# A change to a kernel

A Trainium2 kernel in raw Bass. Each change is traced through the code before it is run; then its result is given, and at the end why.

## The inputs

From the reference program:

~~~python
kernel_name = 'mk_seq_postln_d1_jaxref_r4_5de41b'
~~~

The reference program's inputs, by name, type and shape:

~~~text
L0_attn_embedded: float32 [8, 512, 256]
L0_attn_Wq: float32 [256, 256]
L0_attn_bq: float32 [256]
L0_attn_Wk: float32 [256, 256]
L0_attn_bk: float32 [256]
L0_attn_Wv: float32 [256, 256]
L0_attn_bv: float32 [256]
L0_attn_gamma: float32 [256]
L0_attn_beta: float32 [256]
L0_ffn_w1_w: float32 [1024, 256]
L0_ffn_w1_s: float32 [1024]
L0_ffn_w2_w: float32 [1024, 256]
L0_ffn_w2_s: float32 [1024]
L0_ffn_h1_w: float32 [1024, 1024]
L0_ffn_h1_s: float32 [1024]
L0_ffn_h2_w: float32 [1024, 1024]
L0_ffn_h2_s: float32 [1024]
L0_ffn_w3_w: float32 [256, 1024]
L0_ffn_w3_s: float32 [256]
~~~

## The kernel

This version passes the check below. Parts that the changes do not touch are left out, as marked.

~~~python
from contextlib import ExitStack
import concourse.bass as bass
from concourse import mybir
F32 = mybir.dt.float32
F32R = mybir.dt.float32r
I32 = mybir.dt.int32
ALU = mybir.AluOpType
ACT = mybir.ActivationFunctionType
AX = mybir.AxisListType
P = 128
B, S, D = 8, 512, 256
H, HD = 16, 16
DH = 1024
QT = S // P
DT = D // P
HT = DH // P
QUAD = 4
NQUAD = H // QUAD
SPLIT = 4 * HD
ROWS = SPLIT + 2
VW = HD + 1
VX = 288
EPS = 1e-5
PIECE = 1024
BEHIND = 2
STAGES = 6
SCALE = 1.0 / float(S) ** 0.5
RSQRT_SEED = float(0x5F3759DF)
TINY = 1e-30
NEWTON = 3
STEPS = NQUAD * QT
RING = 4
LAG = 2
X_AT = 5
MAXES = H * QT // 2
SAFE_SQUARES = 1e34
PAIRS = 2 * H
UNITS = H
X2_CUT = 3 * P
KB = 1024
def build_program(nc, x, xT, wqT, wkT, wvT, bqk, bv, gamma, beta, w1T, w2T, h1T, h2T, scales,
                  w3T, s3, ident, out):
    base = (nc.sbuf_base + 63) // 64 * 64
    top = [base]
    def place(name, shape, dt, at=None):
        size = 4
        for n in shape[1:]:
            size *= n
        where = top[0] if at is None else at
        if at is None:
            top[0] += (size + 31) // 32 * 32
        return nc.alloc_sbuf_tensor_at(name, shape, dt, offset=where)
    def both(name, shape, at=None):
        rounded = place(name, shape, F32R, at)
        return rounded, rounded[:].bitcast(F32)
    W1 = place("w1", [P, DT, DH], F32R)
# ... lines 57 to 60 left out
    WQ = place("wq", [P, DT, D], F32)
    WK = place("wk", [P, DT, D], F32)
    WV = place("wv", [P, DT, D], F32)
    A = top[0]
    hidA_hi, hidA_hif = both("hidA_hi", [P, HT, S])
    hidA_full = place("hidA_full", [P, HT, S], F32, top[0])
    hidA_lo, hidA_lof = both("hidA_lo", [P, HT, S])
    Z = place("z", [P, QT, D], F32, A)
    XB = place("x_plus_beta", [P, QT, D], F32, A + 4 * KB)
    PM = place("diag_probs", [P, 2, QUAD, P], F32, A + 24 * KB)
    QKlo, QKlo_f = both("qk_lo", [P, 2 * DT, S], A + 8 * KB)
    QKf = place("qk_full", [P, 2 * DT, S], F32, A + 16 * KB)
    QKhi, QKhi_f = both("qk_hi", [P, 2 * DT, S], A + 24 * KB)
    C = top[0]
    hidC_hi, hidC_hif = both("hidC_hi", [P, HT, S])
    hidC_full = place("hidC_full", [P, HT, S], F32, top[0])
    hidC_lo, hidC_lof = both("hidC_lo", [P, HT, S])
    X2hi, X2hif = both("x2T_hi", [P, DT, S], C)
    X2lo, X2lof = both("x2T_lo", [P, DT, S], C + 4 * KB)
    SIL = place("gate", [P, 2, S], F32, C + 8 * KB)
    PT = place("probsT", [P, RING, QUAD, S], F32, C)
    SQ = place("qk_squares", [P, 2 * DT, S], F32, C + 24 * KB)
    RAW = [place(f"raw_weights{n}", [P, PIECE], F32, at) for n, at in enumerate(
        (C, C + 4 * KB, C + 8 * KB, C + 12 * KB, A, A + 4 * KB))]
    ABS = place("raw_weights_lost", [P, 2, PIECE], F32, C + 16 * KB)
    XT = place("xT_sb", [P, DT, S], F32)
    ZB = place("z_blocks", [P, HD, 2 * HD], F32)
    ST, ST_f = both("stacks", [P, 2, QUAD, 2, S])
    VXT = place("v_ones", [P, QT, VX], F32)
    X = place("x_tok", [P, QT, D], F32)
    Vm = place("v_negative", [P, QT, D], F32, top[0])
    T1 = place("scaled_y", [P, QT, D], F32, top[0])
    OUT = place("out_tok", [P, QT, D], F32)
    GAM = place("gamma_b", [P, D], F32)
    BET = place("beta_b", [P, D], F32)
    BV = place("bv_b", [P, D], F32)
    S3 = place("s3_b", [P, D], F32)
    ID = place("ident_sb", [P, P], F32)
    MASK = place("mask", [P, P], F32)
    ONE = place("ones_col", [P, 32], F32)
    WB = place("w_chunk", [P, 2, S], F32)
    BQK = place("bqk", [P, 2 * DT], F32)
    SC = place("scales", [P, 4, HT], F32)
    NEGM = place("neg_max", [P, 2, P], F32)
    MROW, MROW_f = both("max_rows", [MAXES, 2, 2, P])
    QSUM = place("qk_square_sums", [P, 2 * DT], F32)
    QSUM1 = place("qk_square_sum", [P, 1], F32)
    TABLE = place("table_loads", [P, 2], F32)
    GRANT = place("guard_skipped", [P, STEPS + 1], F32)
    REC = place("rec", [P, HD], F32)
    STAT = place("stats", [P, QT, 6], F32)
    MV = place("mean_var", [P, QT, 2], F32)
    NV = place("neg_half_var", [P, QT], F32)
    NY = place("rstd", [P, QT], F32)
    NY_i = NY[:].bitcast(I32)
    NT = place("newton_tmp", [P, QT], F32)
    LOST = place("lost", [P, 32], F32)
    LOST1 = place("lost_row", [P, 1], F32)
    ONESF = place("ones_f", [P, 1], F32)
    FLAG = place("inexact", [1, 1], I32)
    UNBOUNDED = place("scores_unbounded", [1, 1], I32)
    assert top[0] <= nc.sbuf_usable_end, top[0] - nc.sbuf_usable_end
    qk_rows = nc.dram_tensor("qk_rows", [4, D, 2, S], F32, kind="Internal").ap()
    max_rows = nc.dram_tensor("max_rows_d", [2, H * QT * P], F32, kind="Internal").ap()
    with ExitStack() as ctx:
        PS = ctx.enter_context(nc.psum_tensor("PS", [P, 8, 512], F32))
        def sem(name):
            return ctx.enter_context(nc.semaphore(name))
        consts_in, qk_w_in, v_w_in, bqk_in = sem("consts_in"), sem("qk_w_in"), sem("v_w_in"), sem("bqk_in")
        piece_in = [sem(f"piece_in{n}") for n in range(STAGES)]
        xT_in, x_in = sem("xT_in"), sem("x_in")
        stack_in = [sem("stack_in0"), sem("stack_in1")]
        chunk_in = [sem("chunk_in0"), sem("chunk_in1")]
        rows_stored, max_stored, out_stored = sem("rows_stored"), sem("max_stored"), sem("out_stored")
        consts_set, masks_set = sem("consts_set"), sem("masks_set")
        w_rounded, lost, lost_summed = sem("w_rounded"), sem("lost"), sem("lost_summed")
        lost_row_summed, lost_all_summed = sem("lost_row_summed"), sem("lost_all_summed")
        flag_set = sem("flag_set")
        qk_proj, v_proj = sem("qk_proj"), sem("v_proj")
        qk_biased = sem("qk_biased")
        qk_split = sem("qk_split")
        squared, squares_summed = sem("squared"), sem("squares_summed")
        range_known = sem("range_known")
        v_taken, v_step, v_ready = sem("v_taken"), sem("v_step"), sem("v_ready")
        scored = sem("scored")
        maxed = sem("maxed")
        max_turned = sem("max_turned")
        max_hi_done, max_split = sem("max_hi_done"), sem("max_split")
# ... lines 149 to 165 left out
        def per_batch(body):
            for b in range(B):
                body(b, b == 0, b == B - 1)
        def after(engine, s, b, n, count):
            value = n * b + count
            if value > 0:
                engine.wait_ge(s, value)
        LOADS_S, LOADS_T = 32, 32
        IN_PER_BATCH = 2 * LOADS_S + 2 * LOADS_T
        def after_stack(engine, b, group, transposed):
            had = (2 * LOADS_S + (group // 2) * LOADS_T + LOADS_T) if transposed else (group // 2 + 1) * LOADS_S
            after(engine, stack_in[group % 2], b, IN_PER_BATCH, had)
        def step(layer, m, k):
            return ((layer - 2) * HT + m) * HT + k
        UNIT_AT = {2 + 7 * u + 2 * (u // (UNITS // 2)): u for u in range(UNITS)}
        TURN_AT = {58: 0, 116: 1}
        def bank1(m, which):
            return 4 + (2 * m + 2 + which) % 4
        def bank23(m):
            return 4 + (m + 2) % 4
        def bank_qk(n):
            return (6, 7, 0, 1)[n]
        START_BANKS = (0, 4)
        CHUNKS = 2 * HT + 2 * 2 * HT + QT * 4
        def x2_part(part):
            if part == 0:
                return PS[:, 4:4 + DT, 0:X2_CUT], slice(0, X2_CUT)
            return PS[:, 6, 0:DT * P].rearrange("p (c s) -> p c s", c=DT), slice(X2_CUT, S)
        PIECES = [(src, w, k, PIECE // w.shape[2])
                  for src, w in ((w1T, W1), (w2T, W2), (h1T, G1), (h2T, G2), (w3T, W3))
                  for k in range(0, w.shape[1], PIECE // w.shape[2])]
        N_CONSTS = 6
        @block.sync
        def _(sp):
# ... lines 200 to 207 left out
            def load_stacks(b, group, transposed):
                n, back = 2 * H, 2 * QUAD * (group - 1)
                if group >= 2:
                    if transposed:
                        after(sp, scoredT, b, n, back)
                    else:
                        after(sp, scored, b, UNITS, back // 2)
                elif transposed:
                    after(sp, scored, b, UNITS, back // 2 + UNITS)
                else:
                    after(sp, scoredT, b, n, back)
                if group == 0 and not transposed:
                    after(sp, rows_stored, b, 8 * 16, 8 * 16)
                rows = qk_rows.rearrange("r (d h) a s -> (r d) h a s", d=HD)
                if not transposed:
                    for side in range(2):
                        heads = group * QUAD + 2 * side
                        sp.dma_start(ST_f[side * SPLIT:(side + 1) * SPLIT, group % 2, :, 0, :],
                                     rows[:, heads:heads + 2, :, :].rearrange("p h a s -> p (h a) s")).then_inc(
                                         stack_in[group % 2], 16)
                else:
                    sp.dma_start(ST_f[0:SPLIT, group % 2, :, :, :],
                                 rows[:, group * QUAD:(group + 1) * QUAD, :, :]).then_inc(stack_in[group % 2], 16)
                    if group % 2 == 0:
                        after(sp, max_stored, b, 32, 16 * (group // 2 + 1))
                    sp.dma_start(ST_f[SPLIT:ROWS, group % 2, :, 0, :],
                                 max_rows[:, group * QUAD * S:(group + 1) * QUAD * S].rearrange(
                                     "r (h s) -> r h s", h=QUAD)).then_inc(stack_in[group % 2], 16)
            def store_rows(b):
                for part, done, products in ((QKhi_f, qk_biased, ((0, 1), (0, 2))), (QKlo_f, qk_split, ((2, 3), (1, 3)))):
                    for a in range(2):
                        after(sp, done, b, 2 * DT, (a + 1) * DT)
                        for r in products[a]:
                            sp.dma_start(qk_rows[r, :, a, :].rearrange("(t p) s -> p t s", p=P),
                                         part[:, a * DT:(a + 1) * DT, :]).then_inc(rows_stored, 16)
            def chunks(b, first, count, source):
                for c in range(first, first + count):
                    after(sp, chunk_used, b, CHUNKS, c - 1)
                    src, shape = source(c - first)
                    sp.dma_start(WB[:, c % 2, 0:shape[0] * shape[1]].rearrange("p (k m) -> p k m", m=shape[1]),
                                 src).then_inc(chunk_in[c % 2], 16)
            def store_max(b, half):
                after(sp, max_split, b, 2, half + 1)
                sp.dma_start(max_rows[:, half * MAXES * P:(half + 1) * MAXES * P].rearrange("r (q p) -> q r p", p=P),
                             MROW_f[:, half, :, :]).then_inc(max_stored, 16)
            def start_attention(b):
                store_max(b, 0)
                load_stacks(b, 0, True)
                store_max(b, 1)
            def feed_forward(b, last, general):
                def hidden(src, m):
                    return lambda c: (src.rearrange("(k p) m -> p k m", p=P)[:, 4 * c:4 * c + 4, m * P:(m + 1) * P], (4, P))
                def head_group(g):
                    if not last:
                        load_stacks(b + 1, g, False)
# ... lines 263 to 287 left out
                    c0 += 4
            store_rows(0)
            for g in range(NQUAD):
                load_stacks(0, g, False)
            start_attention(0)
            def attention(b, first, last):
                if not last:
                    after(sp, v_proj, b, QT, QT)
                    sp.dma_start(XT[:], xT[(b + 1) * D:(b + 2) * D, :].rearrange("(t p) s -> p t s", p=P)).then_inc(xT_in, 16)
                load_stacks(b, 1, True)
                load_stacks(b, 2, True)
                after(sp, out_ready, b, QT, 0)
                sp.dma_start(X[:], x[b * S:(b + 1) * S, :].rearrange("(t p) d -> p t d", p=P)).then_inc(x_in, 16)
                if not first:
                    sp.dma_start(out[(b - 1) * S:b * S, :].rearrange("(t p) d -> p t d", p=P), OUT[:]).then_inc(out_stored, 16)
                load_stacks(b, 3, True)
                if not last:
                    store_rows(b + 1)
            def from_first_feed_forward(general):
                def body(b, first, last):
                    if not first:
                        attention(b, first, last)
                    feed_forward(b, last, general)
                per_batch(body)
            attention(0, True, False)
            sp.wait_ge(flag_set, 1)
            inexact = sp.value_load(FLAG[0:1, 0:1], min_val=0, max_val=1)
            with sp.If(inexact):
                from_first_feed_forward(True)
            with sp.Else():
                from_first_feed_forward(False)
# ... lines 319 to 322 left out
            sp.wait_ge(max_stored, 2 * 16 * B)
        @block.gpsimd
        def _(pool):
            nc.gpsimd.memset(MASK[:], 1.0).then_inc(masks_set, 1)
            nc.gpsimd.memset(ONE[:], 0.0).then_inc(masks_set, 1)
            pool.wait_ge(masks_set, 2)
            nc.gpsimd.affine_select(out=MASK[:], in_=MASK[:], compare_op=ALU.is_ge, fill=0.0, base=0,
                                    pattern=[[-1, P]], channel_multiplier=1).then_inc(masks_set, 1)
            nc.gpsimd.memset(ONE[:, HD:HD + 1], 1.0).then_inc(masks_set, 1)
            def low_part(n_before, b, full, hi, lo, m):
                after(pool, hi_done, b, 3 * HT, n_before + m + 1)
                nc.gpsimd.tensor_tensor(lo[:, m, :], full[:, m, :], hi[:, m, :], ALU.subtract).then_inc(lo_done, 1)
            def masks(b, s):
                kt = s % QT
                if s == 0:
                    after(pool, y_done, b, QT, 0)
                after(pool, probs_ready, b, 2 * STEPS, 2 * s + 2)
                after(pool, pv_done, b, STEPS, s - 1)
                nc.gpsimd.tensor_tensor(PM[:, s % 2, :, :], PT[:, s % RING, :, kt * P:(kt + 1) * P],
                                        MASK[:].rearrange("p (a m) -> p a m", a=1).to_broadcast([P, QUAD, P]),
                                        ALU.mult).then_inc(diag_ready, 1)
            def split_qk(b):
                for n in range(2 * DT):
                    after(pool, qk_biased, b, 2 * DT, n + 1)
                    nc.gpsimd.tensor_tensor(QKlo[:, n, :], QKf[:, n, :], QKhi_f[:, n, :],
                                            ALU.subtract).then_inc(qk_split, 1)
            def body(b, first, last):
                for s in range(STEPS):
                    masks(b, s)
                    if s == X_AT:
                        after(pool, x_in, b, 16, 16)
                        nc.gpsimd.tensor_tensor(XB[:], X[:], BET[:].rearrange("p (a d) -> p a d", a=1).to_broadcast(
                            [P, QT, D]), ALU.add).then_inc(beta_added, 1)
                if not last:
                    split_qk(b + 1)
                for m in range(HT):
                    low_part(0, b, hidA_full, hidA_hif, hidA_lo, m)
                for m in range(HT):
                    low_part(HT, b, hidC_full, hidC_hif, hidC_lo, m)
                for m in range(HT):
                    low_part(2 * HT, b, hidA_full, hidA_hif, hidA_lo, m)
            split_qk(0)
            for n in range(len(PIECES)):
                _, w, k, kts = PIECES[n]
                raw = RAW[n % STAGES][:].rearrange("p (k m) -> p k m", k=kts)
                pool.wait_ge(w_rounded, n + 1)
                nc.gpsimd.tensor_tensor(raw, raw, w[:, k:k + kts, :].bitcast(F32), ALU.subtract).then_inc(lost, 1)
            pool.wait_ge(consts_in, 16 * N_CONSTS)
            per_batch(body)
        @block.scalar
        def _(act):
            def take_x2_hi(b, part):
                after(act, x2_turned, b, 2, part + 1)
                src, dst = x2_part(part)
                nc.scalar.activation(X2hi[:, :, dst], src, ACT.Identity).then_inc(x2_hi_done, 1)
            def bias_qk(b, parts):
                for n in parts:
                    after(act, qk_proj, b, 2 * DT, n + 1)
                    nc.scalar.activation(QKf[:, n, :], PS[:, bank_qk(n), :], ACT.Identity,
                                         bias=BQK[:, n:n + 1])
                    nc.scalar.activation(QKhi[:, n, :], PS[:, bank_qk(n), :], ACT.Identity,
                                         bias=BQK[:, n:n + 1]).then_inc(qk_biased, 1)
            def square_qk(b, n):
                after(act, qk_biased, b, 2 * DT, n + 1)
                nc.scalar.activation(SQ[:, n, :], QKhi_f[:, n, :], ACT.Square,
                                     accum_out=QSUM[:, n:n + 1]).then_inc(squared, 1)
            def load_piece(n):
                src, w, k, kts = PIECES[n]
                act.dma_start(RAW[n % STAGES][:].rearrange("p (k m) -> p k m", k=kts),
                              src.rearrange("(k p) m -> p k m", p=P)[:, k:k + kts, :]).then_inc(piece_in[n % STAGES], 16)
            def round_piece(n):
                _, w, k, kts = PIECES[n]
                act.wait_ge(piece_in[n % STAGES], 16 * (n // STAGES + 1))
                nc.scalar.activation(w[:, k:k + kts, :], RAW[n % STAGES][:].rearrange("p (k m) -> p k m", k=kts),
                                     ACT.Identity).then_inc(w_rounded, 1)
            def sum_lost(n):
                act.wait_ge(lost, n + 1)
                if n >= 2:
                    act.wait_ge(lost_summed, n - 1)
                nc.scalar.activation(ABS[:, n % 2, :], RAW[n % STAGES][:], ACT.Abs,
                                     accum_out=LOST[:, n:n + 1]).then_inc(lost_summed, 1)
            def body(b, first, last):
                for s in range(STEPS):
                    for pair in range(2):
                        after(act, scoredT, b, 2 * STEPS, 2 * s + pair + 1)
                        if s >= RING:
                            after(act, pv_done, b, STEPS, s - RING + 1)
                        nc.scalar.activation(PT[:, s % RING, 2 * pair:2 * pair + 2, :],
                                             PS[:, 2 * pair:2 * pair + 2, :], ACT.Exp,
                                             scale=SCALE).then_inc(exp_done, 1)
                if not last:
                    bias_qk(b + 1, range(DT))
                take_x2_hi(b, 0)
                if not last:
                    bias_qk(b + 1, range(DT, 2 * DT))
                take_x2_hi(b, 1)
                nc.scalar.activation(TABLE[:, 0:1], ONESF[:], ACT.Silu)
                for m in range(HT):
                    after(act, ffn1, b, 2 * HT, 2 * m + 1)
                    if m >= 2:
                        after(act, up_done, b, HT, m - 1)
                    nc.scalar.activation(SIL[:, m % 2, :], PS[:, bank1(m, 0), :], ACT.Silu,
                                         scale=SC[:, 0, m:m + 1]).then_inc(gate_done, 1)
                    if m < 2 * DT and not last:
                        square_qk(b + 1, m)
                for layer, full in ((2, hidC_full), (3, hidA_full)):
                    for m in range(HT):
                        after(act, ffn23, b, 2 * HT, (layer - 2) * HT + m + 1)
                        nc.scalar.activation(full[:, m, :], PS[:, bank23(m), :], ACT.Gelu,
                                             scale=SC[:, layer, m:m + 1]).then_inc(gelu_done, 1)
                if not last:
                    nc.scalar.activation(TABLE[:, 1:2], ONESF[:], ACT.Exp)
            act.wait_ge(consts_set, 1)
            nc.scalar.activation(TABLE[:, 0:1], ONESF[:], ACT.Identity)
            act.dma_start(WQ[:], wqT.rearrange("(t p) m -> p t m", p=P)).then_inc(qk_w_in, 16)
            act.dma_start(BQK[:], bqk).then_inc(bqk_in, 16)
            for n in range(STAGES):
                load_piece(n)
            act.wait_ge(bqk_in, 16)
            bias_qk(0, range(2 * DT))
            for n in range(2 * DT):
                square_qk(0, n)
            act.wait_ge(consts_in, 16 * N_CONSTS)
            for n in range(len(PIECES) + BEHIND):
                if n < len(PIECES):
                    round_piece(n)
                if n >= BEHIND:
                    sum_lost(n - BEHIND)
                if 0 <= n - BEHIND < len(PIECES) - STAGES:
                    act.wait_ge(lost_summed, n - BEHIND + 1)
                    load_piece(n - BEHIND + STAGES)
            act.wait_ge(lost_summed, len(PIECES))
            per_batch(body)
        @block.vector
        def _(dve):
            nc.vector.memset(ONESF[:], 1.0).then_inc(consts_set, 1)
            nc.vector.memset(ST_f[SPLIT:ROWS, :, :, 1, :], 1.0).then_inc(consts_set, 1)
            nc.vector.memset(VXT[:], 1.0).then_inc(consts_set, 1)
            nc.vector.memset(NEGM[:], 0.0).then_inc(consts_set, 1)
            def take_v(b):
                after(dve, v_proj, b, QT, QT)
                after(dve, pv_done, b, STEPS, 0)
                nc.vector.tensor_tensor(
                    v_part(slice(0, QT)),
                    PS[:, 2:4, :].rearrange("p a (t h e) -> p (a t) h e", t=2, e=HD),
                    BV[:].rearrange("p (a h e) -> p a h e", a=1, e=HD).to_broadcast([P, QT, H, HD]),
                    ALU.add).then_inc(v_taken, 1)
            def v_part(t):
                return VXT[:, t, 0:H * VW].rearrange("p t (h e) -> p t h e", e=VW)[:, :, :, 0:HD]
            def guard_v(b, t):
                after(dve, v_taken, b, 1, 1)
                if t == 0:
                    after(dve, out_stored, b, 16, -16)
                v, negative = v_part(slice(t, t + 1)), Vm[:, t:t + 1, :].rearrange("p t (h e) -> p t h e", e=HD)
                nc.vector.tensor_scalar(negative, v, 0.0, None, ALU.min).then_inc(v_step, 1)
                after(dve, v_step, b, QT, t + 1)
                nc.vector.scalar_tensor_tensor(out=v, in0=v, scalar=0.0, in1=negative,
                                               op0=ALU.max, op1=ALU.add).then_inc(v_ready, 1)
            def row_max(b, unit, bank=0):
                i, half = divmod(unit, 2)
                after(dve, scored, b, UNITS, unit + 1)
                for side in range(2):
                    h = i // 2 * QUAD + i % 2 + 2 * side
                    at = h % (H // 2) * QT + 2 * half
                    nc.vector.tensor_reduce(NEGM[:, h // (H // 2), at:at + 2],
                                            PS[:, bank + 2 * side:bank + 2 * side + 2, :], AX.X, ALU.max,
                                            negate=True).then_inc(maxed, 1)
            def sum_squares(b):
                after(dve, squared, b, 2 * DT, 2 * DT)
                nc.vector.tensor_reduce(QSUM1[:], QSUM[:], AX.X, ALU.add).then_inc(squares_summed, 1)
            def split_max(b, half):
                after(dve, max_turned, b, 2, half + 1)
                after(dve, max_stored, b, 32, 0)
                nc.vector.tensor_copy(MROW[:, half, 0, :], PS[0:MAXES, 0, 0:P]).then_inc(max_hi_done, 1)
                if half == 0:
                    nc.vector.tensor_scalar(UNBOUNDED[:], PS[0:1, 0, P:P + 1], SAFE_SQUARES, 0.0,
                                            ALU.is_le, ALU.is_equal).then_inc(range_known, 1)
                after(dve, max_hi_done, b, 2, half + 1)
                nc.vector.tensor_tensor(MROW[:, half, 1, :], PS[0:MAXES, 0, 0:P], MROW_f[:, half, 0, :],
                                        ALU.subtract).then_inc(max_split, 1)
            def guard(b, s, bounded):
                if bounded:
                    after(dve, exp_done, b, 2 * STEPS, 2 * s + 2)
                    nc.vector.memset(GRANT[:, s:s + 1], 0.0).then_inc(probs_ready, 2)
                    return
                for pair in range(2):
                    after(dve, exp_done, b, 2 * STEPS, 2 * s + pair + 1)
                    p = PT[:, s % RING, 2 * pair:2 * pair + 2, :]
                    nc.vector.tensor_scalar(p, p, 0.0, None, ALU.max).then_inc(probs_ready, 1)
            def take_z(b, g):
                after(dve, pv_done, b, STEPS, QT * (g + 1))
                nc.vector.transpose(ZB[:], PS[:, 4 + g % 2, :].rearrange("p (r c) -> p c r", c=HD)).then_inc(zT_taken, 1)
                after(dve, zT_taken, b, NQUAD, g + 1)
                nc.vector.tensor_scalar(REC[:].rearrange("p (c e) -> p c e", e=1), ZB[:, :, HD:HD + 1], TINY, None,
                                        ALU.max).then_inc(rec_done, 1)
                after(dve, rec_done, b, 2 * NQUAD, 2 * g + 1)
                nc.vector.reciprocal(REC[:], REC[:]).then_inc(rec_done, 1)
                after(dve, rec_done, b, 2 * NQUAD, 2 * g + 2)
                nc.vector.tensor_tensor(
                    Z[:, g, :].rearrange("p (c e) -> p c e", e=HD), ZB[:, :, 0:HD],
                    REC[:].rearrange("p (c e) -> p c e", e=1).to_broadcast([P, HD, HD]), ALU.mult).then_inc(z_taken, 1)
            def rstd(tiles, step, b, n, count, meanwhile=None):
                done = [count]
                y, nv, t = NY[:, tiles], NV[:, tiles], NT[:, tiles]
                one = tiles.stop - tiles.start == 1
                def then(ins, wait=True):
                    done[0] += 1
                    ins.then_inc(step, 1)
                    if wait:
                        after(dve, step, b, n, done[0])
                then(nc.vector.tensor_scalar(y, MV[:, tiles, 1], EPS, None, ALU.add))
                then(nc.vector.tensor_scalar(nv, y, -0.5, None, ALU.mult), False)
                then(nc.vector.tensor_scalar(NY_i[:, tiles], NY_i[:, tiles], -0.5, RSQRT_SEED, ALU.mult, ALU.add), False)
                if meanwhile is not None:
                    then(meanwhile(), False)
                after(dve, step, b, n, done[0])
                for _ in range(NEWTON):
# ... lines 540 to 545 left out
                    then(nc.vector.scalar_tensor_tensor(out=y, in0=t, scalar=1.5, in1=y,
                                                        op0=ALU.add, op1=ALU.mult))
                return done[0]
            def normalize(src, dst, t):
                return nc.vector.tensor_scalar(dst[:, t, :], src[:, t, :], MV[:, t, 0:1], NY[:, t:t + 1],
                                               ALU.subtract, ALU.mult)
            RS1, RS = 3 + 2 * NEWTON, 3 + 3 * NEWTON
            N_NORM = 2 + RS1
            N_TILE = 2 * N_NORM + 3
            N12 = QT * N_TILE
            def norm_steps(b, count):
                n = [count]
                def then(ins, wait=True):
                    n[0] += 1
                    ins.then_inc(norm_step, 1)
                    if wait:
                        after(dve, norm_step, b, N12, n[0])
                return n, then
            def statistics(src, t, b, n, then, meanwhile=None):
                then(nc.vector.bn_stats(STAT[:, t, :], src[:, t, :]))
                nc.vector.memset(NT[:, t:t + 1], 0.0)
                then(nc.vector.bn_aggr(MV[:, t, :], STAT[:, t, :]))
                n[0] = rstd(slice(t, t + 1), norm_step, b, N12, n[0], meanwhile)
            def first_norm(b, t):
                n, then = norm_steps(b, t * N_TILE)
                after(dve, z_taken, b, NQUAD, t + 1)
                if t == 0:
                    after(dve, x_in, b, 16, 16)
                then(nc.vector.tensor_tensor(Z[:, t, :], Z[:, t, :], X[:, t, :], ALU.add))
                statistics(Z, t, b, n, then, lambda: nc.vector.scalar_tensor_tensor(
                    out=Z[:, t, :], in0=Z[:, t, :], scalar=MV[:, t, 0:1], in1=GAM[:], op0=ALU.subtract, op1=ALU.mult))
                if t == 0:
                    after(dve, beta_added, b, 1, 1)
                then(nc.vector.scalar_tensor_tensor(out=X[:, t, :], in0=Z[:, t, :], scalar=NY[:, t:t + 1],
                                                    in1=XB[:, t, :], op0=ALU.mult, op1=ALU.add), False)
                assert n[0] == t * N_TILE + N_TILE - N_NORM
            def second_norm(b, t):
                n, then = norm_steps(b, t * N_TILE + N_TILE - N_NORM)
                after(dve, norm_step, b, N12, n[0])
                statistics(X, t, b, n, then)
                assert n[0] == (t + 1) * N_TILE
                normalize(X, X, t).then_inc(x2_ready, 1)
            def split_x2(b):
                for part in range(2):
                    after(dve, x2_hi_done, b, 2, part + 1)
                    src, dst = x2_part(part)
                    nc.vector.tensor_tensor(X2lo[:, :, dst], src, X2hif[:, :, dst], ALU.subtract).then_inc(x2_split, 1)
            N_LAST = 3 * QT + RS
            def add_y(b, tiles, back=0):
                for t in tiles:
                    if t == 0:
                        after(dve, x2_ready, b, QT, QT)
                        after(dve, out_stored, b, 16, 0)
                    after(dve, y_done, b, QT, t + 1 - QT * back)
                    nc.vector.tensor_tensor(T1[:, t, :], PS[:, bank23(t), 0:D], S3[:], ALU.mult).then_inc(y_taken, 1)
                    after(dve, y_taken, b, QT, t + 1 - QT * back)
                    nc.vector.tensor_tensor(X[:, t, :], X[:, t, :], T1[:, t, :], ALU.add).then_inc(last_step, 1)
                    after(dve, last_step, b, N_LAST, 2 * t + 1 - N_LAST * back)
                    nc.vector.bn_stats(STAT[:, t, :], X[:, t, :]).then_inc(last_step, 1)
# ... lines 605 to 617 left out
            def attention(b, first, bounded):
                for s in range(STEPS):
                    guard(b, s, bounded)
                    if LAG - 1 <= s < LAG + 2 and not first:
                        last_norm(b, (s - LAG + 1,))
                    g, ago = divmod(s - (QT - 1 + LAG), QT)
                    if ago == 0 and g >= 0:
                        take_z(b, g)
                    if ago == 1 and g >= 0:
                        first_norm(b, g)
                    if ago == 2 and g >= 0:
                        second_norm(b, g)
                for g in range(NQUAD):
                    last_ago = STEPS - 1 - (QT - 1 + LAG) - QT * g
                    if last_ago < 0:
                        take_z(b, g)
                    if last_ago < 1:
                        first_norm(b, g)
                    if last_ago < 2:
                        second_norm(b, g)
            def body(b, first, last):
                after(dve, range_known, b, 1, 1)
                nc.vector.memset(GRANT[:, STEPS:], 0.0)
                unbounded = dve.value_load(UNBOUNDED[0:1, 0:1], min_val=0, max_val=1)
                with dve.If(unbounded):
                    attention(b, first, False)
                with dve.Else():
                    attention(b, first, True)
                split_x2(b)
                if not last:
                    take_v(b + 1)
                for m in range(HT):
                    after(dve, gate_done, b, HT, m + 1)
                    after(dve, ffn1, b, 2 * HT, 2 * m + 2)
                    if m == 0 and not last:
                        after(dve, qk_split, b, 2 * DT, 4 * DT)
                    if m == 4 and not last:
                        sum_squares(b + 1)
                        after(dve, rows_stored, b, 8 * 16, 16 * 16)
                    nc.vector.scalar_tensor_tensor(out=hidA_full[:, m, :], in0=PS[:, bank1(m, 1), :],
                                                   scalar=SC[:, 1, m:m + 1], in1=SIL[:, m % 2, :],
                                                   op0=ALU.mult, op1=ALU.mult).then_inc(up_done, 1)
                    after(dve, up_done, b, HT, m + 1)
                    nc.vector.tensor_copy(hidA_hi[:, m, :], hidA_full[:, m, :]).then_inc(hi_done, 1)
                for layer, full, hi in ((2, hidC_full, hidC_hi), (3, hidA_full, hidA_hi)):
                    for m in range(HT):
                        if not last:
                            for n in range(step(layer, m, 0), step(layer, m, HT)):
                                if n in TURN_AT:
                                    split_max(b + 1, TURN_AT[n])
                                if n in UNIT_AT:
                                    row_max(b + 1, UNIT_AT[n])
                        after(dve, gelu_done, b, 2 * HT, (layer - 2) * HT + m + 1)
                        nc.vector.tensor_copy(hi[:, m, :], full[:, m, :]).then_inc(hi_done, 1)
                        if not last and layer == 2 and m < QT:
                            guard_v(b + 1, m)
                add_y(b, range(QT - 1))
                if last:
                    last_norm(B)
            dve.wait_ge(consts_in, 16 * N_CONSTS)
            dve.wait_ge(consts_set, 4)
            take_v(0)
            for t in range(QT):
                guard_v(0, t)
            sum_squares(0)
            for half in range(2):
                for unit in range(half * UNITS // 2, (half + 1) * UNITS // 2):
                    row_max(0, unit, START_BANKS[unit % 2])
                split_max(0, half)
            dve.wait_ge(lost_summed, len(PIECES))
            nc.vector.tensor_reduce(LOST1[:], LOST[:, 0:len(PIECES)], AX.X, ALU.add).then_inc(lost_row_summed, 1)
            dve.wait_ge(lost_all_summed, 1)
            nc.vector.tensor_scalar(FLAG[:], PS[0:1, 7, 0:1], 0.0, None, ALU.not_equal).then_inc(flag_set, 1)
            per_batch(body)
        @block.tensor
        def _(pe):
            def project(b, parts):
                after(pe, xT_in, b, 16, 16)
                for n in parts:
                    if n == 0:
                        after(pe, y_taken, b, QT, -QT)
                    if n == DT:
                        after(pe, exp_done, b, 2 * STEPS, 0)
                    w, c = (WQ, WK)[n // DT], n % DT
                    for k in range(DT):
                        ins = nc.tensor.matmul(PS[:, bank_qk(n), :], w[:, k, c * P:(c + 1) * P], XT[:, k, :],
                                               start=(k == 0), stop=(k == DT - 1))
                    ins.then_inc(qk_proj, 1)
            def project_v(b, tiles):
                if b == 0:
                    pe.wait_ge(v_w_in, 16)
                for t in tiles:
                    for k in range(DT):
                        ins = nc.tensor.matmul(PS[:, 2 + t // 2, t % 2 * D:(t % 2 + 1) * D],
                                               XT[:, k, t * P:(t + 1) * P], WV[:, k, :],
                                               start=(k == 0), stop=(k == DT - 1))
                    ins.then_inc(v_proj, 1)
            def row_scores(b, unit, behind_turn=False, banks=(0,)):
# ... lines 716 to 719 left out
                if unit == 0:
                    after(pe, qk_biased, b, 2 * DT, 2 * DT)
                    after(pe, v_taken, b, 1, 1)
                elif unit >= len(banks):
                    after(pe, maxed, b, PAIRS, 2 * (unit - len(banks) + 1))
                if behind_turn:
                    after(pe, max_split, b, 2, 1)
                for n, qt in enumerate((2 * half, 2 * half + 1)):
                    for side in range(2):
                        rows = slice(side * SPLIT, (side + 1) * SPLIT)
                        ins = nc.tensor.matmul(PS[:, banks[unit % len(banks)] + 2 * side + n, :],
                                               ST[rows, group % 2, slot, 0, qt * P:(qt + 1) * P],
                                               ST[rows, group % 2, slot + 1, 0, :],
                                               start=True, stop=True)
                ins.then_inc(scored, 1)
            def keep_warm(bank, products):
                for _ in range(products):
                    nc.tensor.matmul(PS[:, bank, :], W1[:, 0, 0:P], W1[:, 0, 0:512], start=True, stop=True)
            def turn_max(b, half, pairs):
                after(pe, maxed, b, PAIRS, pairs)
                if half == 0:
                    after(pe, squares_summed, b, 1, 1)
                    nc.tensor.matmul(PS[0:1, 0, P:P + 1], QSUM1[:], ONESF[:], start=True, stop=True)
                nc.tensor.transpose(PS[:, 0, 0:P], NEGM[:, half, :], ID[:]).then_inc(max_turned, 1)
            def scores_T(b, s):
                g, kt = divmod(s, QT)
                if kt == 0:
                    after_stack(pe, b, g, True)
                for pair in range(2):
                    if s:
                        after(pe, exp_done, b, 2 * STEPS, 2 * s + pair - 1)
                    else:
                        after(pe, max_split, b, 2, 2)
                        after(pe, maxed, b, PAIRS, PAIRS)
                    for j in (2 * pair, 2 * pair + 1):
                        ins = nc.tensor.matmul(PS[:, j, :], ST[0:ROWS, g % 2, j, 1, kt * P:(kt + 1) * P],
                                               ST[0:ROWS, g % 2, j, 0, :], start=True, stop=True)
                    ins.then_inc(scoredT, 1)
            def values(b, s):
                g, kt = divmod(s, QT)
                bank = 4 + g % 2
                if kt == 0:
                    if g < 2:
                        after(pe, y_taken, b, QT, g - 1)
                    else:
                        after(pe, zT_taken, b, NQUAD, g - 1)
                after(pe, probs_ready, b, 2 * STEPS, 2 * s + 2)
                after(pe, v_ready, b, QT, QT)
                lo, hi = kt * P, (kt + 1) * P
                for j in range(QUAD):
                    nc.tensor.matmul(PS[32 * j:32 * j + 32, bank, lo:S], ONE[:, 0:32],
                                     PT[:, s % RING, j, lo:S], start=(kt == 0), stop=False,
                                     skip_group_check=True)
                if kt:
                    for j in range(QUAD):
                        h = g * QUAD + j
                        nc.tensor.matmul(PS[32 * j:32 * j + 32, bank, 0:lo], VXT[:, kt, VW * h:VW * h + 32],
                                         PT[:, s % RING, j, 0:lo], start=False, stop=False,
                                         skip_group_check=True)
                after(pe, diag_ready, b, STEPS, s + 1)
                for j in range(QUAD):
                    h = g * QUAD + j
                    ins = nc.tensor.matmul(PS[32 * j:32 * j + HD, bank, lo:hi], VXT[:, kt, VW * h:VW * h + HD],
                                           PM[:, s % 2, j, :], start=False, stop=(kt == QT - 1),
                                           skip_group_check=True)
                ins.then_inc(pv_done, 1)
# ... lines 786 to 797 left out
            def feed_forward(b, last, general):
                chunk = [0]
                def beside(n):
                    if last:
                        return
                    if n in TURN_AT:
                        turn_max(b + 1, TURN_AT[n], (TURN_AT[n] + 1) * H)
                    if n in UNIT_AT:
                        row_scores(b + 1, UNIT_AT[n], behind_turn=UNIT_AT[n] == UNITS // 2)
                def product(out, kts, weights, data, when, signal, per_chunk, swapped=False, meanwhile=None):
                    for k in range(kts):
                        if meanwhile is not None:
# ... lines 810 to 828 left out
                    if general:
                        nc.tensor.drain().then_inc(chunk_used, 1)
                for m in range(HT):
                    for which, w in ((0, W1), (1, W2)):
# ... lines 833 to 838 left out
                        product(PS[:, bank1(m, which), :], DT, lambda k: w[:, k, m * P:(m + 1) * P],
                                lambda k: (X2hi[:, k, :], X2lo[:, k, :], X2hif[:, k, :], X2lof[:, k, :]),
                                None, ffn1, DT)
                for layer, w, (hi, lo, hif, lof) in (
                        (2, G1, (hidA_hi, hidA_lo, hidA_hif, hidA_lof)),
                        (3, G2, (hidC_hi, hidC_lo, hidC_hif, hidC_lof))):
                    for m in range(HT):
                        if layer == 2 and m < 4:
                            after(pe, (gate_done, up_done)[m % 2], b, HT, 7 + m // 2)
                        else:
                            after(pe, gelu_done, b, 2 * HT, (layer - 2) * HT + m - 3)
                        product(PS[:, bank23(m), :], HT, lambda k: w[:, k, m * P:(m + 1) * P],
                                lambda k: (hi[:, k, :], lo[:, k, :], hif[:, k, :], lof[:, k, :]),
                                (layer - 2) * HT if m == 0 else None, ffn23, 4,
                                meanwhile=lambda k: beside(step(layer, m, k)))
                for t in range(QT):
                    if not last and t * LAG % QT == 0:
                        scores_T(b + 1, t * LAG // QT)
                    tok = slice(t * P, (t + 1) * P)
                    after(pe, gelu_done, b, 2 * HT, HT + 5 + t)
                    product(PS[:, bank23(t), 0:D], HT, lambda k: W3[:, k, :],
                            lambda k: (hidA_hi[:, k, tok], hidA_lo[:, k, tok], hidA_hif[:, k, tok], hidA_lof[:, k, tok]),
                            2 * HT if t == 0 else None, y_done, 2, swapped=True)
            pe.wait_ge(qk_w_in, 16 * 2)
            project(0, range(2 * DT))
# ... lines 864 to 866 left out
            for half in range(2):
                for unit in range(half * UNITS // 2, (half + 1) * UNITS // 2):
                    row_scores(0, unit, behind_turn=unit == UNITS // 2, banks=START_BANKS)
                if half == 1:
                    pe.wait_ge(w_rounded, 1)
                    after(pe, maxed, 0, PAIRS, PAIRS - 2)
                    keep_warm(START_BANKS[UNITS % 2], 5)
                turn_max(0, half, (half + 1) * H)
            keep_warm(4, 3)
            for s in range(LAG):
                scores_T(0, s)
                keep_warm(4, 2)
            pe.wait_ge(lost_row_summed, 1)
            nc.tensor.matmul(PS[0:1, 7, 0:1], LOST1[:], ONESF[:], start=True, stop=True).then_inc(lost_all_summed, 1)
            pe.wait_ge(masks_set, 4)
            def attention(b):
                for s in range(LAG, STEPS):
                    scores_T(b, s)
                    values(b, s - LAG)
                for s in range(STEPS - LAG, STEPS):
                    values(b, s)
            def next_projections(b, last):
                if not last:
                    project(b + 1, range(DT))
                else:
                    keep_warm(7, 8)
                turn_x2(b, 0, last)
                if not last:
                    project(b + 1, range(DT, 2 * DT))
                    project_v(b + 1, range(QT - 1))
                else:
                    keep_warm(7, 32)
                turn_x2(b, 1, last)
                if not last:
                    project_v(b + 1, range(QT - 1, QT))
                else:
                    keep_warm(7, 4)
            def from_first_feed_forward(general):
                def body(b, first, last):
                    if not first:
                        attention(b)
                    next_projections(b, last)
                    feed_forward(b, last, general)
                per_batch(body)
            attention(0)
            pe.wait_ge(flag_set, 1)
            inexact = pe.value_load(FLAG[0:1, 0:1], min_val=0, max_val=1)
            pe.wait_ge(w_rounded, len(PIECES))
            with pe.If(inexact):
                from_first_feed_forward(True)
            with pe.Else():
                from_first_feed_forward(False)
_INS = {
# ... lines 920 to 923 left out
def kernel(L0_attn_embedded, L0_attn_Wq, L0_attn_bq, L0_attn_Wk, L0_attn_bk, L0_attn_Wv, L0_attn_bv,
# ... lines 925 to 930 left out
    def turned(w):
        return np.ascontiguousarray(np.asarray(w).T)
    def dim_major(w):
        w = np.asarray(w)
        return w.reshape(H, HD, *w.shape[1:]).swapaxes(0, 1).reshape(w.shape)
    def by_partition(*vectors):
        return np.ascontiguousarray(np.concatenate([np.asarray(v).reshape(-1, P) for v in vectors]).T)
# ... lines 938 to 951 left out
    args = {name: nc.dram_tensor(name + "_dram", shape, F32, kind="ExternalInput").ap()
            for name, shape in _INS.items()}
    args["out"] = nc.dram_tensor("out_dram", (B * S, D), F32, kind="ExternalOutput").ap()
# ... lines 955 to 958 left out
~~~

## The check

Each version is built for the chip and then run in the instruction-level simulator with its race detector on. The run must end, and the outputs must be finite and agree with the reference within bounds. A version can fail by a data race, a semaphore race, a deadlock, NaN or inf, wrong values, a read of memory that it has not written, or a refusal by the build. The simulator fills memory that was never written with NaN and refuses most reads of bytes that still belong to an earlier tile. The race detector takes semaphore waits and drains, with what follows from them, as order. Queue order serves between TensorE's matmuls and transposes, except in the row-tile case below; on another engine it does not order a compute instruction's write after an earlier compute instruction's read, whatever the distance. It also counts as data races, when nothing orders them, two engines on one PSUM bank and 32-partition quadrant, reads included; two matmuls from different row tiles of one tiling mode into one bank and quadrant; and two Pool instructions in which different Q7 cores both read or both write the same 16 partitions, the cores being counted from each operand's start partition. A wait on an engine's compute instruction covers its earlier compute instructions. Most reads of SBUF or PSUM bytes last written under another tensor's name are refused, padding included.

## Change 1, to the kernel above

~~~diff
--- before.py
+++ after.py
@@ -4,6 +4,8 @@
 F32 = mybir.dt.float32
 F32R = mybir.dt.float32r
 I32 = mybir.dt.int32
+U16 = mybir.dt.uint16
+BF16 = mybir.dt.bfloat16
 ALU = mybir.AluOpType
 ACT = mybir.ActivationFunctionType
 AX = mybir.AxisListType
@@ -22,8 +24,7 @@
 VX = 288
 EPS = 1e-5
 PIECE = 1024
-BEHIND = 2
-STAGES = 6
+STAGES = 3
 SCALE = 1.0 / float(S) ** 0.5
 RSQRT_SEED = float(0x5F3759DF)
 TINY = 1e-30
@@ -32,6 +33,7 @@
 RING = 4
 LAG = 2
 X_AT = 5
+SUMMED_AT = 11
 MAXES = H * QT // 2
 SAFE_SQUARES = 1e34
 PAIRS = 2 * H
@@ -80,16 +82,16 @@
     SIL = place("gate", [P, 2, S], F32, C + 8 * KB)
     PT = place("probsT", [P, RING, QUAD, S], F32, C)
     SQ = place("qk_squares", [P, 2 * DT, S], F32, C + 24 * KB)
-    RAW = [place(f"raw_weights{n}", [P, PIECE], F32, at) for n, at in enumerate(
-        (C, C + 4 * KB, C + 8 * KB, C + 12 * KB, A, A + 4 * KB))]
-    ABS = place("raw_weights_lost", [P, 2, PIECE], F32, C + 16 * KB)
+    JUNK = place("low_halves", [P, 2, PIECE], BF16, C + 16 * KB)
     XT = place("xT_sb", [P, DT, S], F32)
     ZB = place("z_blocks", [P, HD, 2 * HD], F32)
     ST, ST_f = both("stacks", [P, 2, QUAD, 2, S])
     VXT = place("v_ones", [P, QT, VX], F32)
+    RAW2_AT = top[0]
     X = place("x_tok", [P, QT, D], F32)
     Vm = place("v_negative", [P, QT, D], F32, top[0])
     T1 = place("scaled_y", [P, QT, D], F32, top[0])
+    RAW = [place("raw_weights0", [P, PIECE], F32, top[0])]
     OUT = place("out_tok", [P, QT, D], F32)
     GAM = place("gamma_b", [P, D], F32)
     BET = place("beta_b", [P, D], F32)
@@ -98,7 +100,9 @@
     ID = place("ident_sb", [P, P], F32)
     MASK = place("mask", [P, P], F32)
     ONE = place("ones_col", [P, 32], F32)
+    RAW.append(place("raw_weights1", [P, PIECE], F32, top[0]))
     WB = place("w_chunk", [P, 2, S], F32)
+    RAW.append(place("raw_weights2", [P, PIECE], F32, RAW2_AT))
     BQK = place("bqk", [P, 2 * DT], F32)
     SC = place("scales", [P, 4, HT], F32)
     NEGM = place("neg_max", [P, 2, P], F32)
@@ -133,7 +137,7 @@
         chunk_in = [sem("chunk_in0"), sem("chunk_in1")]
         rows_stored, max_stored, out_stored = sem("rows_stored"), sem("max_stored"), sem("out_stored")
         consts_set, masks_set = sem("consts_set"), sem("masks_set")
-        w_rounded, lost, lost_summed = sem("w_rounded"), sem("lost"), sem("lost_summed")
+        w_rounded, lost_summed = sem("w_rounded"), sem("lost_summed")
         lost_row_summed, lost_all_summed = sem("lost_row_summed"), sem("lost_all_summed")
         flag_set = sem("flag_set")
         qk_proj, v_proj = sem("qk_proj"), sem("v_proj")
@@ -297,6 +301,8 @@
                 load_stacks(b, 1, True)
                 load_stacks(b, 2, True)
                 after(sp, out_ready, b, QT, 0)
+                if first:
+                    sp.wait_ge(lost_summed, len(PIECES))
                 sp.dma_start(X[:], x[b * S:(b + 1) * S, :].rearrange("(t p) d -> p t d", p=P)).then_inc(x_in, 16)
                 if not first:
                     sp.dma_start(out[(b - 1) * S:b * S, :].rearrange("(t p) d -> p t d", p=P), OUT[:]).then_inc(out_stored, 16)
@@ -362,11 +368,6 @@
                 for m in range(HT):
                     low_part(2 * HT, b, hidA_full, hidA_hif, hidA_lo, m)
             split_qk(0)
-            for n in range(len(PIECES)):
-                _, w, k, kts = PIECES[n]
-                raw = RAW[n % STAGES][:].rearrange("p (k m) -> p k m", k=kts)
-                pool.wait_ge(w_rounded, n + 1)
-                nc.gpsimd.tensor_tensor(raw, raw, w[:, k:k + kts, :].bitcast(F32), ALU.subtract).then_inc(lost, 1)
             pool.wait_ge(consts_in, 16 * N_CONSTS)
             per_batch(body)
         @block.scalar
@@ -396,10 +397,10 @@
                 nc.scalar.activation(w[:, k:k + kts, :], RAW[n % STAGES][:].rearrange("p (k m) -> p k m", k=kts),
                                      ACT.Identity).then_inc(w_rounded, 1)
             def sum_lost(n):
-                act.wait_ge(lost, n + 1)
                 if n >= 2:
                     act.wait_ge(lost_summed, n - 1)
-                nc.scalar.activation(ABS[:, n % 2, :], RAW[n % STAGES][:], ACT.Abs,
+                halves = RAW[n % STAGES][:].bitcast(U16).rearrange("p (m two) -> p m two", two=2)
+                nc.scalar.activation(JUNK[:, n % 2, :], halves[:, :, 0], ACT.Identity,
                                      accum_out=LOST[:, n:n + 1]).then_inc(lost_summed, 1)
             def body(b, first, last):
                 for s in range(STEPS):
@@ -443,14 +444,13 @@
             for n in range(2 * DT):
                 square_qk(0, n)
             act.wait_ge(consts_in, 16 * N_CONSTS)
-            for n in range(len(PIECES) + BEHIND):
-                if n < len(PIECES):
-                    round_piece(n)
-                if n >= BEHIND:
-                    sum_lost(n - BEHIND)
-                if 0 <= n - BEHIND < len(PIECES) - STAGES:
-                    act.wait_ge(lost_summed, n - BEHIND + 1)
-                    load_piece(n - BEHIND + STAGES)
+            for n in range(len(PIECES)):
+                round_piece(n)
+                sum_lost(n)
+                if n + STAGES < len(PIECES):
+                    act.wait_ge(w_rounded, n + 1)
+                    act.wait_ge(lost_summed, n + 1)
+                    load_piece(n + STAGES)
             act.wait_ge(lost_summed, len(PIECES))
             per_batch(body)
         @block.vector
@@ -627,6 +627,12 @@
                         first_norm(b, g)
                     if ago == 2 and g >= 0:
                         second_norm(b, g)
+                    if first and s == SUMMED_AT:
+                        dve.wait_ge(lost_summed, len(PIECES))
+                        nc.vector.tensor_reduce(LOST1[:], LOST[:, 0:len(PIECES)], AX.X, ALU.add).then_inc(lost_row_summed, 1)
+                    if first and s == SUMMED_AT + 2:
+                        dve.wait_ge(lost_all_summed, 1)
+                        nc.vector.tensor_scalar(FLAG[:], PS[0:1, 7, 0:1], 0.0, None, ALU.not_equal).then_inc(flag_set, 1)
                 for g in range(NQUAD):
                     last_ago = STEPS - 1 - (QT - 1 + LAG) - QT * g
                     if last_ago < 0:
@@ -684,10 +690,6 @@
                 for unit in range(half * UNITS // 2, (half + 1) * UNITS // 2):
                     row_max(0, unit, START_BANKS[unit % 2])
                 split_max(0, half)
-            dve.wait_ge(lost_summed, len(PIECES))
-            nc.vector.tensor_reduce(LOST1[:], LOST[:, 0:len(PIECES)], AX.X, ALU.add).then_inc(lost_row_summed, 1)
-            dve.wait_ge(lost_all_summed, 1)
-            nc.vector.tensor_scalar(FLAG[:], PS[0:1, 7, 0:1], 0.0, None, ALU.not_equal).then_inc(flag_set, 1)
             per_batch(body)
         @block.tensor
         def _(pe):
@@ -876,13 +878,14 @@
             for s in range(LAG):
                 scores_T(0, s)
                 keep_warm(4, 2)
-            pe.wait_ge(lost_row_summed, 1)
-            nc.tensor.matmul(PS[0:1, 7, 0:1], LOST1[:], ONESF[:], start=True, stop=True).then_inc(lost_all_summed, 1)
             pe.wait_ge(masks_set, 4)
             def attention(b):
                 for s in range(LAG, STEPS):
                     scores_T(b, s)
                     values(b, s - LAG)
+                    if b == 0 and s - LAG == SUMMED_AT:
+                        pe.wait_ge(lost_row_summed, 1)
+                        nc.tensor.matmul(PS[0:1, 7, 0:1], LOST1[:], ONESF[:], start=True, stop=True).then_inc(lost_all_summed, 1)
                 for s in range(STEPS - LAG, STEPS):
                     values(b, s)
             def next_projections(b, last):
~~~

### Trace

**Step 1. The diff, hunk by hunk.**
- dtypes: adds `U16`, `BF16`.
- constants: `BEHIND` is removed, `STAGES` goes from 6 to 3, `SUMMED_AT = 11` is added.
- SBUF: `ABS` becomes `JUNK` (BF16, at `C + 16 * KB`). The six `RAW` slots in areas A and C become three: `raw_weights0` at `top[0]` after `T1`, `raw_weights1` at `top[0]` before `WB`, `raw_weights2` at `RAW2_AT`, which is the start of `X`.
- semaphores: `lost` is dropped.
- SP: with `first`, waits `lost_summed` = `len(PIECES)` before loading `X`.
- Pool: the loop of subtractions is removed.
- ACT: `sum_lost` reads the low uint16 halves of RAW; the loop rounds, sums and reloads without a lag.
- DVE: the `LOST1` reduction and `FLAG` move into `attention`, at s = 11 and 13.
- PE: the bank 7 matmul moves after `values(0, 11)`.

**Step 2. Piece counts.** `W1` and `W2` have 2 k-rows of 1024, one row per piece: 2 pieces each. `G1` and `G2` give 8 each. `W3` has 8 k-rows of 256, four per piece: 2. The total is 22, within `LOST`'s 32 columns. Slots run 0, 1, 2, 0, and so on; piece 21 uses slot 0. `piece_in[0]` reaches 16 × 8 for it, which is what `16 * (n // STAGES + 1)` asks.

**Step 3. The new ACT loop.** At n = 0, `round_piece(0)` waits `piece_in[0] >= 16`, then `sum_lost(0)` reads the same raw bytes. Before `load_piece(3)` come `act.wait_ge(w_rounded, 1)` and `act.wait_ge(lost_summed, 1)`, so both readers have finished before the slot is refilled. At n = 10, counts 11 and 11 protect the load of piece 13. At n = 18, the last load is piece 21. `JUNK` alternates, and `n >= 2` waits `lost_summed >= n - 1`, closing the reuse.

**Step 4. Low halves.** The `RAW` bitcast to uint16 gives 2048 elements; the view `[:, :, 0]` has 1024, matching `JUNK`'s 1024 BF16 elements. The output is SBUF, so the PSUM write rule is not involved. All summands are nonnegative integers, so a sum is zero exactly when each low half is zero. A false alarm selects the general branch. This place closes.

**Step 5. `JUNK` bytes.** It covers C+16 KiB to C+20 KiB; `SQ` begins at C+24 KiB. `PT` spans C to C+32 KiB, but the first Exp follows `act.wait_ge(lost_summed, len(PIECES))`. No overlap in time remains.

**Step 6. `raw_weights2` on `X`.** The first writer of `X` in batch 0 is the SP load. It now follows `sp.wait_ge(lost_summed, len(PIECES))`, after every read of the slot. DVE reads `X` only after `x_in`. The new wait closes it.

**Step 7. `raw_weights1` on `WB`.** `place` with an explicit address does not advance `top`, so `WB` starts on the same byte and has the same 4 KiB. `WB` is filled through `chunks`, for the feed-forward. SP reaches that only after `sp.wait_ge(flag_set, 1)`, and the flag follows the complete `lost_summed` count. The body of SP's `feed_forward` is partly left out, but its printed entry is behind that wait.

**Step 8. `raw_weights0`: which tensors hold these bytes?** After `X` has advanced `top`, four declarations follow: `Vm = place("v_negative", [P, QT, D], F32, top[0])`, `T1` at `top[0]`, `raw_weights0` at `top[0]`, and `OUT` without an address. None of the first three moves `top`. All four start at one offset and each is 4 KiB. `OUT` and `T1` in batch 0 are used after the first feed-forward, which is behind the flag. `Vm` remains.

**Step 9. When is `Vm` first written?** DVE's prologue runs `take_v(0)`, then `guard_v(0, t)` for t = 0 to 3. Each writes 1 KiB of `Vm` with `nc.vector.tensor_scalar(negative, v, 0.0, None, ALU.min)` and reads it back in `scalar_tensor_tensor`. Before that write, the wait about these bytes is `after(dve, out_stored, b, 16, -16)`; for b = 0 the value is -16, so it is not emitted.

**Step 10. Does another wait order this against `raw_weights0`?** ACT issues `load_piece(0)` early, after `consts_set` and two other DMA issues. Before `guard_v(0, 0)`, DVE waits for `consts_in`, `consts_set`, `v_proj` and `v_taken`. None counts `piece_in[0]`. The one printed wait on `piece_in` is in `round_piece`, and ACT's earlier signals, `qk_biased` and `squared`, are issued before it. The Trainium skill's DMA page states that ordering a DMA rests on its completion semaphore being waited for; issue on ACT's queue gives DVE none.

So the DMA write of piece 0 and DVE's write of `Vm` touch the same bytes unordered. In addition `round_piece(0)` and `sum_lost(0)` read those bytes while DVE may write them, and `load_piece(3)` rewrites them with no wait on `v_ready`. DVE's former `lost_summed` wait stood after `guard_v`, so it never covered this; formerly RAW lay in areas A and C, away from `Vm`. The lines left out around PE's `project_v(0)` would have to wait on a piece to alter this; nothing printed points to one.

**Step 11. The moved flag.** At s = 11 DVE has done `guard(11)` before waiting for all pieces, and ACT sums all pieces before its first Exp. PE waits for `lost_row_summed` after `values(0, 11)`, which needs guards up to 11 only. `scores_T(13)` is already issued, needing Exp of step 12. DVE at s = 13 waits for the matmul, which waits only on s = 11. No cycle appears.

Bank 7 was last used for q/k projection, read before `qk_biased`. Its next projection follows PE's `flag_set` wait, after DVE's read. `values` uses banks 4 and 5. No bank conflict arises.

**Step 12. Weighing.** The unordered sharing of `v_negative` with `raw_weights0` exists on every schedule, early in the prologue. A consequence could be ACT reading bytes last written under the name `v_negative`, or DVE reading piece bytes, which would be refused; wrong weights could also follow. Those depend on timing, whereas the missing order does not. The forecast is a data race on SBUF between the ACT-issued weight DMA, with its ACT readers, and DVE's `guard_v(0, t)`.

Verdict before the run: it fails with a data race (chance of passing: 4 in 100).

### Result

The version read memory that it had not written, or went out of bounds.

~~~text
RuntimeError: Attempt to read data for sbuf tensor raw_weights0_82 (id: 39) accessed memory that's potentially conflicting with
  - v_negative_80 (line 54, 
~~~

## Trying a fix

Steps 8 to 10 found this fault. The refused read is ACT's of raw_weights0_82 (id 39); the conflicting v_negative_80 is Vm, written by guard_v(0, t). Line 54 belongs to the v_negative entry, where the message is cut. Slot 0 needs bytes idle until lost_summed reaches 22.

~~~diff
--- before.py
+++ after.py
@@ -92,5 +92,5 @@
     Vm = place("v_negative", [P, QT, D], F32, top[0])
     T1 = place("scaled_y", [P, QT, D], F32, top[0])
-    RAW = [place("raw_weights0", [P, PIECE], F32, top[0])]
+    RAW = [place("raw_weights0", [P, PIECE], F32, C)]
     OUT = place("out_tok", [P, QT, D], F32)
     GAM = place("gamma_b", [P, D], F32)
~~~

At C the slot ends at C+4 KiB, below JUNK at C+16 KiB and SQ at C+24 KiB. PT is first written there by Exp, after ACT waits for all 22 sums. The space total is unchanged, since neither address moves top. The other slots stay behind the waits on lost_summed and flag_set. The remaining risk is a fault hidden by the early stop, in the moved flag or the uint16 view; a pass is likely. Chance of passing: 88 in 100.

The patched version passed the check.

The run confirms that moving slot 0 to C removes the refusal and that no second fault stood behind it in the check; the patched version was not run on a chip. The patch cures the fault without a new wait. It gives up only the change's move of slot 0 out of areas A and C. The code shows A as another place: `Z` is first written after `pv_done`, which follows Exp and so the complete `lost_summed`.

## Why change 1 failed

The check's rule on bytes last written under another tensor's name decides the case. Before the change, RAW lay in areas A and C, away from `Vm`, so `guard_v(0, t)` needed no order against the weight pieces.

A chip could be harmed too (not run): negative parts of v could replace raw weights before they are rounded. The Trainium skill's DMA page leaves ordering to completion semaphores, and no printed wait of DVE before `guard_v(0, t)` counts one for the piece.

The trace in hindsight. Steps 8 to 10 reached the real overlap; the forecast failed in step 12. It says the refusal and wrong weights "depend on timing, whereas the missing order does not", and so ranks the race first. It did not place `guard_v` between the landing of piece 0 and its read. In the printed code the load is issued before `bias_qk(0, ...)`, while `round_piece(0)` comes only after `act.wait_ge(consts_in, 16 * N_CONSTS)` and the squares. That leaves room for DVE's writes, and the stated rule refuses such a read when it executes.

Step 11 errs: "Bank 7 was last used for q/k projection". `START_BANKS = (0, 4)` makes the odd units' `row_scores` write banks 4 to 7, which `row_max` reads. The conclusion holds, since PE's wait on `lost_row_summed` covers those earlier DVE reads.

Step 4 does not show that the low 16 bits hold everything F32R rounding drops; the patched version keeps that form.

To carry over. When a staging buffer is moved onto another tensor's bytes, list every early writer of each name there and find the wait against the load and its readers. If a write can fall between the load and the read, weigh the refusal under the other name before a race report.
